# A change to a kernel

A Trainium2 kernel in Tile for eight cores. Each change is traced through the code before it is run; then its result is given, and at the end why.

## The inputs

From the reference program:

~~~python
kernel_name = 'mk_conv_preact_d2_conv_nhwc768_r2_94e408'
~~~

The reference program's inputs, by name, type and shape, before any split over the cores:

~~~text
x: bfloat16 [4, 32, 32, 384]
L0_conv_in_proj_w: bfloat16 [384, 384]
L0_conv_conv_w: bfloat16 [192, 1, 3, 3]
L0_conv_conv_b: bfloat16 [192]
L0_conv_x_proj_w: bfloat16 [4, 56, 192]
L0_conv_dt_projs_w: bfloat16 [4, 192, 24]
L0_conv_dt_projs_b: bfloat16 [4, 192]
L0_conv_A_logs: bfloat16 [768, 16]
L0_conv_Ds: bfloat16 [768]
L0_conv_out_norm_g: bfloat16 [192]
L0_conv_out_norm_b: bfloat16 [192]
L0_conv_out_proj_w: bfloat16 [384, 192]
L1_conv_w_qkv: bfloat16 [384, 1152]
L1_conv_b_qkv: bfloat16 [1152]
L1_conv_w_proj: bfloat16 [384, 384]
L1_conv_b_proj: bfloat16 [384]
L1_conv_rel_pos_h: bfloat16 [95, 32]
L1_conv_rel_pos_w: bfloat16 [95, 32]
~~~

## The kernel

This version passes the check below. Parts that the changes do not touch are left out, as marked.

~~~python
import ml_dtypes
import numpy as np
import concourse.bass as bass
import concourse.tile as tile
from concourse import mybir
from concourse.libnrt import PhysicalAddress, logical_to_physical_core_id
from concourse.replica_groups import get_dma_mask_from_physical
F32 = mybir.dt.float32
BF = mybir.dt.bfloat16
AF = mybir.ActivationFunctionType
ALU = mybir.AluOpType
AX = mybir.AxisListType
PSUM = bass.MemoryType.PSUM
GROUPS = [list(range(8))]
def input_shard_spec():
    return {
        "x": (("core_a", "core_b"), None, None, None),
        "L0_conv_dt_projs_w": (None, "hbm", None),
        "L0_conv_dt_projs_b": (None, "hbm"),
    }
def _np_consts():
    bf = ml_dtypes.bfloat16
    c = {}
    c["ident"] = np.eye(128, dtype=np.float32).astype(bf)
    w = np.zeros((128, 184), np.float32)
    for p in range(128):
        w[p, 88 + p // 16] = 1.0
    c["sel"] = w.astype(bf)
    e = np.zeros((96, 1536), np.float32)
    e[np.arange(1536) // 16, np.arange(1536)] = 1.0
    c["spread"] = e.astype(bf)
    g = np.zeros((384, 32), np.float32)
    g[np.arange(384), np.arange(384) // 12] = 1.0
    c["grp"] = (g / 12).astype(np.float32).reshape(3, 128, 32).transpose(1, 0, 2).copy()
    c["grpt"] = g.T.copy()
    e = -np.ones((96, 2, 96), np.float32)
    e[np.arange(96), 0, np.arange(96)] = 191.0
    c["cen"] = e.astype(bf)
    c["zero"] = np.zeros((128, 512), np.float32).astype(bf)
    t = np.arange(1024, dtype=np.float32)
    freqs = (1.0 / np.float32(10000.0) ** (np.arange(0, 32, 4, dtype=np.float32)[:8] / np.float32(32))).astype(np.float32)
    f = np.concatenate([(t % 32)[:, None] * freqs[None], np.floor(t / 32)[:, None] * freqs[None]], -1)
    cosf, sinf = np.cos(f), np.sin(f)
    p = np.arange(128) % 32
    sgn = np.where(p % 2 == 0, -1.0, 1.0)[:, None]
    co = cosf[:, p // 2].T
    si = sinf[:, p // 2].T * sgn
    sc = np.float32(32 ** -0.5)
    c["ropeq"] = np.stack([co, si], 1).astype(bf)
    c["ropek"] = np.stack([co * sc, si * sc], 1).astype(bf)
    ks = np.zeros((4, 128, 1024), np.float32)
    tt = np.arange(1024)
    for h in range(4):
        a, b, m = ((h + 1) % 4) * 32, ((h + 2) % 4) * 32, ((h + 3) % 4) * 32
        ks[h, a + tt // 32, tt] = 1.0
        ks[h, b + tt % 32, tt] = 1.0
        ks[h, m, tt] = 1.0
    c["kstat"] = ks.astype(bf)
    return c
def kernel(tc, ins, outs):
    nc = tc.nc
    out = outs[0]
    V, S, G, T, Y = nc.vector, nc.scalar, nc.gpsimd, nc.tensor, nc.sync
    consts = {k: nc.inline_tensor(v, name=f"c_{k}") for k, v in _np_consts().items()}
    pid = nc.partition_id()
    half = pid % 2
    other = (pid + 1) % 2
    from contextlib import ExitStack
    with ExitStack() as es:
        P = es.enter_context(tc.tile_pool(name="pers", bufs=1))
        W = es.enter_context(tc.tile_pool(name="work", bufs=2))
        esC = ExitStack()
        C = esC.enter_context(tc.tile_pool(name="scanp", bufs=1))
        esA = ExitStack()
        A = esA.enter_context(tc.tile_pool(name="pa", bufs=1))
        PS = es.enter_context(tc.tile_pool(name="ps", bufs=1, space=PSUM))
        bigs = {}
        def big_pool(name, bufs):
            if "es" in bigs:
                bigs["es"].close()
            bigs["es"] = ExitStack()
            bigs["pool"] = bigs["es"].enter_context(tc.tile_pool(name=name, bufs=1, space=PSUM, reuse_waits="tile"))
            bigs["bufs"] = bufs
        big_pool("ps_a", 2)
        es.callback(lambda: bigs["es"].close())
        def big(name):
            return bigs["pool"].tile([128, 1024], F32, name=name, tag="big", bufs=bigs["bufs"])
        def small(name):
            return PS.tile([128, 512], F32, name=name, tag="small", bufs=3)
        def opst(name):
            return PS.tile([128, 512], F32, name=name, tag="ops", bufs=1)
        def mm(o, l, r, start=True, stop=True):
            return T.matmul(o, l, r, start=start, stop=stop)
        xtok = A.tile([128, 8, 384], BF, name="xtok")
# ... lines 95 to 97 left out
        ident = P.tile([128, 128], BF, name="ident")
        S.dma_start(out=ident[:], in_=consts["ident"][:])
        grp = P.tile([128, 3, 32], F32, name="grp")
        S.dma_start(out=grp[:], in_=consts["grp"][:])
        grpt = P.tile([32, 384], F32, name="grpt")
        S.dma_start(out=grpt[:], in_=consts["grpt"][:])
        w1 = A.tile([96, 2, 2, 384], BF, name="w1")
        wi = ins["L0_conv_in_proj_w"].rearrange("(g h p) c -> h p g c", g=2, h=2)
        cw = A.tile([96, 2, 9], BF, name="cw")
        cwv = ins["L0_conv_conv_w"].rearrange("d a y x -> d (a y x)")
        vecs = P.tile([96, 3, 2], BF, name="vecs")
        xpw = A.tile([112, 2, 2, 96], BF, name="xpw")
        xpv = ins["L0_conv_x_proj_w"].rearrange("k c d -> (k c) d").rearrange("(q m) d -> m q d", q=2)
        xpd = A.tile([24, 2, 4, 96], BF, name="xpd")
        wo = C.tile([128, 3, 2, 96], BF, name="wo")
        wov = ins["L0_conv_out_proj_w"].rearrange("(i p) d -> p i d", p=128)
        hs = ((0, half), (1, other))
        def vec_load(q, nm):
            for s, hv in hs:
                Y.dma_start(out=vecs[:, q, s:s + 1], in_=ins[nm].rearrange("(d o) -> d o", o=1)[bass.ds(hv * 96, 96), :])
        for s, hv in hs:
            Y.dma_start(out=w1[:, s, :, :], in_=wi[bass.ds(hv, 1), :, :, :])
        for s, hv in hs:
            Y.dma_start(out=cw[:, s, :], in_=cwv[bass.ds(hv * 96, 96), :])
        dtw = A.tile([96, 4, 24], BF, name="dtw")
        Y.dma_start(out=dtw[:], in_=ins["L0_conv_dt_projs_w"].rearrange("k d r -> d k r"))
        for s, hv in hs:
            Y.dma_start(out=xpd[:, s, :, :], in_=ins["L0_conv_x_proj_w"].rearrange("k c d -> c k d")[0:24, :, bass.ds(hv * 96, 96)])
        for s, hv in hs:
            Y.dma_start(out=xpw[:, :, s, :], in_=xpv[:, :, bass.ds(hv * 96, 96)])
        vec_load(0, "L0_conv_conv_b")
        dtb = A.tile([96, 4], BF, name="dtb")
        Y.dma_start(out=dtb[:], in_=ins["L0_conv_dt_projs_b"].rearrange("k d -> d k"))
        alog = A.tile([12, 4, 128], BF, name="alog")
        av = ins["L0_conv_A_logs"].rearrange("r n -> (r n)").rearrange("(k h j p) -> h j k p", k=4, h=2, j=12)
        Y.dma_start(out=alog[:], in_=av[bass.ds(half, 1), :, :, :])
        dsk = A.tile([96, 4], BF, name="dsk")
        dsv = ins["L0_conv_Ds"].rearrange("(k d) -> d k", k=4)
        Y.dma_start(out=dsk[:], in_=dsv[bass.ds(half * 96, 96), :])
        for s, hv in hs:
            Y.dma_start(out=wo[:, :, s, :], in_=wov[:, :, bass.ds(hv * 96, 96)])
        sel = P.tile([128, 184], BF, name="sel")
        S.dma_start(out=sel[:], in_=consts["sel"][:])
        mhalf = P.tile([128, 8], F32, name="mhalf")
        G.memset(mhalf[:], -0.5)
        pad = A.tile([96, 2, 34, 34], BF, name="pad")
        G.memset(pad[:], 0.0)
        def group_stats(bs, fill=None, work=(), work2=(), work3=()):
            mv = W.tile([128, 3, 2], F32, name="mv")
            for i in range(3):
                V.bn_aggr(mv[:, i, :], bs[:, i, :, :])
            m2 = W.tile([128, 3, 1], F32, name="m2")
            V.tensor_tensor(m2[:], mv[:, :, 0:1], mv[:, :, 0:1], ALU.mult)
            V.tensor_tensor(mv[:, :, 1:2], mv[:, :, 1:2], m2[:], ALU.add)
            gp = opst("gp")
            for i in range(3):
                mm(gp[0:32, 0:2], grp[:, i, :], mv[:, i, :], start=(i == 0), stop=(i == 2))
            for f in work:
                f()
            if fill is not None:
                warm(3, fill)
            gs = W.tile([32, 4], F32, name="gs")
            V.tensor_copy(gs[:, 0:2], gp[0:32, 0:2])
            V.tensor_tensor(gs[:, 2:3], gs[:, 0:1], gs[:, 0:1], ALU.mult)
            V.scalar_tensor_tensor(gs[:, 3:4], gs[:, 1:2], 1e-5, gs[:, 2:3], ALU.add, ALU.subtract)
            G.tensor_tensor(gs[:, 1:2], gs[:, 3:4], mhalf[0:32, 0:1], ALU.pow)
            for f in work2:
                f()
            if fill is not None:
                warm(3, fill)
            V.scalar_tensor_tensor(gs[:, 2:3], gs[:, 0:1], -1.0, gs[:, 1:2], ALU.mult, ALU.mult)
            gb = opst("gb")
            for i in range(3):
                mm(gb[:, 2 * i:2 * i + 2], grpt[:, i * 128:(i + 1) * 128], gs[:, 1:3])
            for f in work3:
                f()
            if fill is not None:
                warm(2, fill)
            rs = W.tile([128, 3, 2], F32, name="rs")
            V.tensor_copy(rs[:], gb[:, 0:6].rearrange("p (a b) -> p a b", a=3))
            return rs
        xT = P.tile([128, 3, 1024], BF, name="xT")
        bs0 = W.tile([128, 3, 2, 6], F32, name="bs")
# ... lines 181 to 187 left out
        H2 = (slice(0, 512), slice(512, 1024))
        xn = A.tile([128, 3, 1024], BF, name="xn")
        def warm(n, src):
            for _ in range(n):
                pt = small("warm")
                mm(pt[:], ident[:], src)
        w1T = A.tile([128, 3, 2, 2, 96], BF, name="w1T")
        dg = A.tile([96, 2, 9, 96], BF, name="dg")
        dtT = A.tile([24, 4, 96], BF, name="dtT")
        MT = A.tile([96, 2, 4, 96], BF, name="MT")
        xpB = C.tile([96, 2, 4, 8, 16], BF, name="xpB")
        xpC = C.tile([96, 2, 4, 8, 16], BF, name="xpC")
        Acol = C.tile([128, 48], F32, name="Acol")
        dsum = A.tile([96, 1], F32, name="dsum")
        dsd = C.tile([96, 96], BF, name="dsd")
        cwf = A.tile([96, 9], F32, name="cwf")
        perm = P.tile([128, 128], BF, name="perm")
        woT = P.tile([96, 2, 384], BF, name="woT")
        def tr_w1(c):
            pt = small("w1t")
            for g in range(4):
                mm(pt[:, g * 96:(g + 1) * 96], w1[:, g // 2, g % 2, c * 128:(c + 1) * 128], ident[0:96, 0:96])
            S.copy(w1T[:, c, :, :, :], pt[:, 0:384].rearrange("p (a b c) -> p a b c", a=2, b=2))
        def diag(s):
            G.tensor_tensor(dg[:, s, :, :], ident[0:96, 0:96].unsqueeze(1).broadcast_to([96, 9, 96]),
                            cw[:, s, :].unsqueeze(2).broadcast_to([96, 9, 96]), ALU.mult)
        def tr_dt():
            pt = small("dtt")
            for k in range(4):
                mm(pt[0:24, k * 96:(k + 1) * 96], dtw[:, k, :], ident[0:96, 0:96])
            S.copy(dtT[:], pt[0:24, 0:384].rearrange("p (k d) -> p k d", k=4))
        def tr_mt(s):
            pt = small("mt")
            for k in range(4):
                mm(pt[0:96, k * 96:(k + 1) * 96], xpd[:, s, k, :], dtT[:, k, :])
            S.copy(MT[:, s, :, :], pt[0:96, 0:384].rearrange("p (k d) -> p k d", k=4))
        def tr_bc(s):
            pt = small("xpt")
            for q in range(2):
                mm(pt[0:96, q * 112:(q + 1) * 112], xpw[:, q, s, :], ident[0:112, 0:112])
            pv = pt[0:96, 0:224].rearrange("p (k c) -> p k c", k=4)
            S.copy(xpB[:, s, :, :, :], pv[:, :, 24:40].unsqueeze(2).broadcast_to([96, 4, 8, 16]))
            S.copy(xpC[:, s, :, :, :], pv[:, :, 40:56].unsqueeze(2).broadcast_to([96, 4, 8, 16]))
        def tr_a():
            pt = small("alt")
            for k in range(4):
                mm(pt[:, 12 * k:12 * k + 12], alog[:, k, :], ident[0:12, 0:12])
            V.tensor_scalar(Acol[:], pt[:, 0:48], 80.0, None, ALU.min)
        xc = C.tile([96, 2, 1024], BF, name="xc")
        xcc = C.tile([96, 2, 1024], BF, name="xcc")
        gsz = P.tile([96, 2, 1024], BF, name="gsz")
        bsz = P.tile([96, 2, 1024], BF, name="bsz")
        delta = C.tile([96, 4, 1024], BF, name="delta")
        du = C.tile([96, 4, 1024], BF, name="du")
        Br, Cr = {}, {}
        def in_proj(s, g, n):
            pt = small(f"ip{g}")
            for c in range(3):
                mm(pt[0:96, :], w1T[:, c, s, g, :], xn[:, c, H2[n]], start=(c == 0), stop=(c == 2))
            return pt
        def bc_rep(k, which, p, eng):
            src = xc if k % 2 == 0 else xcc
            wt, store = ((xpB, Br), (xpC, Cr))[which]
            if p == 0 and k % 2 == 0:
                store[k // 2] = C.tile([128, 2, 2, 512], BF, name="BC"[which] + "r", bufs=2)
            pt = (small if k < 2 else opst)(f"bc{k}")
            for s in range(2):
                mm(pt[:], wt[:, s, k, :, :].rearrange("p a b -> p (a b)"), src[:, s, p::2], start=(s == 0), stop=(s == 1))
            if eng is S:
                S.copy(store[k // 2][:, k % 2, p, :], pt[:])
            else:
                V.tensor_copy(store[k // 2][:, k % 2, p, :], pt[:])
        E = mybir.EngineType
        with tc.manual_schedule(engines={E.Activation, E.DVE, E.PE, E.Pool}):
# ... lines 262 to 281 left out
            acc = A.tile([96, 16, 32], F32, name="acc")
            for tp in range(9):
                dy, dx = tp // 3, tp % 3
                src = pad[:, 1, 16 + dy:32 + dy, dx:dx + 32]
                if tp == 0:
                    V.tensor_scalar(acc[:], src, cwf[:, 0:1], None, ALU.mult)
                else:
                    V.scalar_tensor_tensor(acc[:], src, cwf[:, tp:tp + 1], acc[:], ALU.mult, ALU.add)
            def xcc_copy(s):
                V.tensor_copy(xcc[:, s, :].rearrange("p (w h) -> p w h", w=32), xc[:, s, :].rearrange("p (h w) -> p w h", w=32))
            for s, n in ((0, 0), (0, 1), (1, 0)):
                pt = small(f"cv{s}")
                for tp in range(9):
                    dy, dx = tp // 3, tp % 3
                    mm(pt[0:96, :], dg[:, s, tp, :], pad[:, s, 16 * n + dy:16 * n + dy + 16, dx:dx + 32], start=(tp == 0), stop=(tp == 8))
                S.activation(xc[:, s, H2[n]], pt[0:96, :], AF.Silu, bias=vecs[:, 0, s:s + 1])
                if s == 0:
                    tr_bc(n)
            S.activation(xc[:, 1, H2[1]], acc[:].rearrange("p a b -> p (a b)"), AF.Silu, bias=vecs[:, 0, 1:2])
            xcc_copy(0)
            tr_a()
            zp = [in_proj(0, 1, n) for n in range(2)]
            xcc_copy(1)
            V.tensor_copy(gsz[:, 0, H2[0]], zp[0][0:96, :])
            def dt_proj(k):
                src = xc if k % 2 == 0 else xcc
                pt = big(f"dt{k}")
                for p in range(2):
                    for s in range(2):
                        mm(pt[0:96, H2[p]], MT[:, s, k, :], src[:, s, p::2], start=(s == 0), stop=(s == 1))
                S.activation(delta[:, k, :], pt[0:96, :], AF.Softplus, bias=dtb[:, k:k + 1])
            def du_mul(k):
                src = xc if k % 2 == 0 else xcc
                (V if k < 1 else G).tensor_tensor(du[:, k, :].rearrange("p (t m) -> p t m", t=2), delta[:, k, :].rearrange("p (t m) -> p t m", t=2),
                                                   src[:, 0, :].rearrange("p (m t) -> p t m", t=2), ALU.mult)
            dt_proj(0)
            dt_proj(1)
            V.tensor_reduce(dsum[:], dsk[:], AX.X, ALU.add)
            V.tensor_scalar(dsd[:], ident[0:96, 0:96], dsum[:, 0:1], None, ALU.mult)
            du_mul(0)
            du_mul(1)
            bc_rep(0, 0, 0, V)
            V.tensor_copy(gsz[:, 0, H2[1]], zp[1][0:96, :])
            bc_rep(0, 0, 1, V)
            dt_proj(2)
# ... lines 327 to 331 left out
            for n in range(2):
                pt = in_proj(1, 1, n)
                V.tensor_copy(gsz[:, 1, H2[n]], pt[0:96, :])
            for p in range(2):
                bc_rep(0, 1, p, V)
            du_mul(2)
            du_mul(3)
        wq = P.tile([128, 3, 1152], BF, name="wq")
        bq = P.tile([128, 2, 6], BF, name="bq")
        wp = P.tile([128, 3, 384], BF, name="wp")
        ropeq = P.tile([128, 2, 512], BF, name="ropeq")
        ropek = P.tile([128, 2, 1024], BF, name="ropek")
        kext = P.tile([128, 12, 1024], BF, name="kext")
        relp = P.tile([64, 2, 4, 32], BF, name="relp")
        bvc = P.tile([128, 3], BF, name="bvc")
        bpr = P.tile([1, 384], BF, name="bpr")
        qext = P.tile([128, 12, 512], BF, name="qext")
        wqs = P.tile([128, 3, 2, 128], BF, name="wqs")
        cen = P.tile([96, 2, 96], BF, name="cen")
        def const_loads():
            D = Y.dma_start
# ... lines 353 to 355 left out
            yield
            D(out=cen[:], in_=consts["cen"][:])
            D(out=wp[:], in_=ins["L1_conv_w_proj"].rearrange("(i p) m -> p i m", p=128))
            yield
# ... lines 360 to 362 left out
            D(out=bq[:, 0, :], in_=bqv[0:768].rearrange("(i p) -> p i", p=128))
            for two in range(2):
                D(out=bq[two:128:2, 1, :], in_=bqv[0:768].rearrange("(i p t) -> t p i", p=64, t=2)[1 - two])
            yield
            D(out=bvc[:], in_=bqv[768:1152].rearrange("(i p) -> p i", p=128))
            D(out=bpr[:], in_=ins["L1_conv_b_proj"].rearrange("(o c) -> o c", o=1))
            yield
            for r in range(4):
                D(out=relp[0:47, 0, r, :], in_=ins["L1_conv_rel_pos_h"][bass.ds(half * 16, 47), :])
                D(out=relp[0:63, 1, r, :], in_=ins["L1_conv_rel_pos_w"][0:63, :])
                if r % 2:
                    yield
            D(out=ropeq[:], in_=consts["ropeq"][:, :, bass.ds(half * 512, 512)])
            yield
            for a in range(2):
                D(out=ropek[:, a, :], in_=consts["ropek"][:, a, :])
                yield
            for hd in range(12):
                D(out=kext[:, hd, :], in_=consts["kstat"][hd % 4])
                yield
                if hd % 2:
                    D(out=qext[:, hd - 1, :], in_=consts["zero"][:])
                    D(out=qext[:, hd, :], in_=consts["zero"][:])
                    yield
        one1 = P.tile([1, 128], BF, name="one1")
        G.memset(one1[:], 1.0)
        onec = P.tile([96, 1], BF, name="onec")
        G.memset(onec[:], 1.0)
        bpv = P.tile([1, 384], BF, name="bpv")
        rt = P.tile([128, 128], BF, name="rt")
        def side_work():
            for s in range(2):
                pt = opst("wot")
                for i in range(3):
                    mm(pt[0:96, i * 128:(i + 1) * 128], wo[:, i, s, :], ident[:])
                S.copy(woT[:, s, :], pt[0:96, 0:384])
                yield
            pt = opst("relt")
            mm(pt[:, 0:47], relp[0:47, 0, :, :].rearrange("p a b -> p (a b)"), ident[0:47, 0:47])
            mm(pt[:, 64:127], relp[0:63, 1, :, :].rearrange("p a b -> p (a b)"), ident[0:63, 0:63])
            S.copy(rt[:, 0:47], pt[:, 0:47])
            S.copy(rt[:, 64:127], pt[:, 64:127])
            yield
            pt = opst("bpv_ps")
            for i in range(3):
                mm(pt[0:1, 0:384], bvc[:, i:i + 1], wp[:, i, :], start=(i == 0), stop=False)
            mm(pt[0:1, 0:384], one1[:, 0:1], bpr[:], start=False, stop=True)
            S.copy(bpv[:], pt[0:1, 0:384])
            yield
        def wqs_work():
            for i in range(3):
                wv = wq[:, i, 0:768].rearrange("p (b c m t) -> p b c m t", b=2, c=3, t=2)
                ws = wqs[:, i, :, :].rearrange("p b (m t) -> p b m t", t=2)
                for t in range(2):
                    S.copy(ws[:, :, :, t], wv[:, :, 0, :, 1 - t])
                yield
        def gate_work():
            for s in range(2):
                S.activation(gsz[:, s, :], gsz[:, s, :], AF.Silu)
            for s in range(2):
                S.activation(bsz[:, s, :], gsz[:, s, :], AF.Identity, scale=gcol[:, 2 + s:3 + s])
                S.activation(gsz[:, s, :], gsz[:, s, :], AF.Identity, scale=gcol[:, s:s + 1])
        gcol = C.tile([96, 4], F32, name="gcol")
        spread = C.tile([96, 1536], BF, name="spread")
        Y.dma_start(out=spread[:], in_=consts["spread"][:])
        hb = [C.tile([128, 2, 514], BF, name=f"hb{i}") for i in range(3)]
        for t_ in hb:
            G.memset(t_[:, :, 0:1], 0.0)
            G.memset(t_[:, :, 513:514], 0.0)
        one16 = C.tile([16, 96], BF, name="one16")
        G.memset(one16[:], 1.0)
        yy = P.tile([96, 2, 512], BF, name="yy")
        scr = P.tile([1, 1], F32, name="scr")
        big_pool("ps_b", 1)
        yps = [bigs["pool"].tile([128, 512], F32, name=f"yps{p}") for p in range(2)]
        for p in range(2):
            mm(yps[p][0:96, :], dsd[:], xc[:, 0, p::2], start=True, stop=False)
        def y_acc(k, p, lhs, rhs, stop=False):
            if k % 2 == 0:
                mm(yps[p][0:96, :], lhs, rhs, start=False, stop=stop)
                return
            rv = rhs.rearrange("p (a b h) -> p b h a", a=16, b=2)
            yv = [t_[0:96, :].rearrange("p (h q a) -> p q h a", h=16, q=2) for t_ in yps]
            for b in range(2):
                mm(yv[b][:, p, :, :], lhs, rv[:, b, :, :], start=False, stop=stop)
        esA.close()
        esW = ExitStack()
        WA = esW.enter_context(tc.tile_pool(name="wa", bufs=2, reuse_waits="tile"))
        side, wside, loads = side_work(), wqs_work(), const_loads()
        E = mybir.EngineType
        NB = 24
        st = {}
        def where(b):
            dr, j = b // 12, b % 12
            F, L = (0, 1) if dr == 0 else (1, 0)
            return dr, j, F, L
        def load(b, part=None):
            dr, j, F, L = where(b)
            if part == 1:
                r = slice(8 * j, 8 * j + 8)
                Y.dma_start(out=st[b]["dur"][:], in_=du[r, 2 * dr:2 * dr + 2, :].unsqueeze(1).broadcast_to([8, 16, 2, 1024]))
                return
            dtr = WA.tile([128, 2, 1024], BF, name="dtr", bufs=2)
            dur = WA.tile([128, 2, 1024], BF, name="dur", bufs=2)
            r = slice(8 * j, 8 * j + 8)
            for t_, src in ((dtr, delta), (dur, du))[:1 if part == 0 else 2]:
                Y.dma_start(out=t_[:], in_=src[r, 2 * dr:2 * dr + 2, :].unsqueeze(1).broadcast_to([8, 16, 2, 1024]))
            st[b] = dict(dtr=dtr, dur=dur)
        def decay(b):
# ... lines 472 to 477 left out
            a = WA.tile([128, 2, 2, 512], BF, name="a", bufs=3)
            ap = WA.tile([128, 2, 512], F32, name="ap", bufs=3)
# ... lines 480 to 486 left out
        def inject(b):
            dr, j, F, L = where(b)
            d = st[b]
            db = WA.tile([128, 2, 2, 512], BF, name="db", bufs=3)
            dv = d["dur"][:].rearrange("p t (a m) -> p t a m", a=2)
            for t in range(2):
                (V if b == 0 or (b == 1 and t == 0) else G).tensor_tensor(db[:, t, :, :], dv[:, t, :, :], Br[dr][:, t, :, :], ALU.mult)
            d.update(db=db)
        def fold(b):
            dr, j, F, L = where(b)
            d = st[b]
            t1 = WA.tile([128, 2, 512], BF, name="t1", bufs=2)
            V.tensor_tensor(t1[:], d["a"][:, :, L, :], d["db"][:, :, F, :], ALU.mult)
            bps = []
            for t in range(2):
                bp = small("bp")
                mm(bp[:], ident[:], t1[:, t, :], start=True, stop=False)
                mm(bp[:], ident[:], d["db"][:, t, L, :], start=False, stop=True)
                bps.append(bp)
            d["bp"] = bps
        def cross(b):
            dr, j, F, L = where(b)
            d = st[b]
            cfa = WA.tile([128, 2, 512], BF, name="cfa", bufs=2)
            if b % 3 == 2 and b < NB - 2:
                for t, e in ((0, V), (1, G)):
                    e.tensor_tensor(cfa[:, t, :], d["a"][:, t, F, :], Cr[dr][:, t, F, :], ALU.mult)
            else:
                V.tensor_tensor(cfa[:], d["a"][:, :, F, :], Cr[dr][:, :, F, :], ALU.mult)
            d["cfa"] = cfa
        def scan(b):
            dr, j, F, L = where(b)
            d = st[b]
            h = hb[b % 3]
            for t in range(2):
                o, x0, x1_ = h[:, t, 1:513], d["ap"][:, t, :], d["bp"][t][:]
                if dr == 0:
                    V.tensor_tensor_scan(o, x0, x1_, 0.0, ALU.mult, ALU.add)
                else:
                    V.tensor_tensor_scan(o[:, ::-1], x0[:, ::-1], x1_[:, ::-1], 0.0, ALU.mult, ALU.add)
        def emit_y(b):
            dr, j, F, L = where(b)
# ... lines 529 to 531 left out
            g1 = WA.tile([128, 2, 512], BF, name="g1", bufs=2)
            g2 = WA.tile([128, 2, 512], BF, name="g2", bufs=2)
            V.tensor_tensor(g1[:], h[:, :, 1:513], Cr[dr][:, :, L, :], ALU.mult)
            V.tensor_tensor(g2[:], d["cfa"][:], h[:, :, pv_], ALU.mult)
            w = sel[:, 88 - 8 * j:184 - 8 * j]
            end = b == NB - 1
            for t, q, gg in ((1, L, g1), (1, F, g2), (0, L, g1), (0, F, g2)) if end else ((1, L, g1), (0, L, g1), (1, F, g2), (0, F, g2)):
                y_acc(2 * dr + t, q, w, gg[:, t, :], stop=end and t == 0)
                if end and t == 0:
                    (S.copy if q == L else V.tensor_copy)(yy[:, q, :], yps[q][0:96, :])
            if end:
                S.activation(scr[:], mhalf[0:1, 0:1], AF.Exp)
        dct = {}
        def direct_a(k):
            F = k // 2
            cb = WA.tile([16, 512], BF, name="cb", bufs=1)
            V.tensor_tensor(cb[:], Br[k // 2][0:16, k % 2, F, :], Cr[k // 2][0:16, k % 2, F, :], ALU.mult)
            dct[k] = opst("cb_ps")
            mm(dct[k][0:96, :], one16[:], cb[:])
        def direct_b(k):
            F = k // 2
            tm = WA.tile([96, 512], BF, name="tm", bufs=1)
            V.tensor_tensor(tm[:], dct[k][0:96, :], du[:, k, H2[F]], ALU.mult)
            y_acc(k, F, ident[0:96, 0:96], tm[:])
        with tc.manual_schedule(engines={E.Activation, E.DVE, E.PE, E.SP, E.Pool}):
            load(0, 0)
            load(1, 0)
# ... lines 559 to 569 left out
            for b in range(NB):
# ... lines 571 to 577 left out
                if b == 1:
                    for s in range(2):
                        G.tensor_scalar(gcol[:, s:s + 1], vecs[:, 1, s:s + 1], 1.0 / 192, None, ALU.mult)
                        G.tensor_copy(gcol[:, 2 + s:3 + s], vecs[:, 2, s:s + 1])
                scan(b)
# ... lines 583 to 593 left out
                else:
                    next(side, None)
                if b in (14, 15, 16):
                    next(wside)
                if b == NB - 2:
                    gate_work()
            for _ in side:
                pass
            for _ in loads:
                pass
        esW.close()
        esC.close()
        big_pool("ps_c", 2)
        B = es.enter_context(tc.tile_pool(name="pb", bufs=1, reuse_waits="tile"))
        WB = es.enter_context(tc.tile_pool(name="wb", bufs=2, reuse_waits="tile"))
        vext = B.tile([128, 8, 12, 33], BF, name="vext")
        G.memset(vext[:, :, :, 32:33], 1.0)
        yo = B.tile([96, 2, 512], BF, name="yo")
        with tc.collective(replica_groups=GROUPS, shared_outs=[yo[:]], sems=1) as cc:
            for arm in tc.SwitchCoreId([mybir.EngineType.Pool], n=128):
                l = arm.logical
                d = logical_to_physical_core_id(l ^ 1, arm.node_id_4, trn_type="TRN2")
                pa = PhysicalAddress.from_phys(d)
                mask = get_dma_mask_from_physical(arm.pa.phys, d)
                cc.remote_dma(yo[:], yy[:], remote_sem=cc.sems[0], pid=pa.pnc, routing_id=pa.rid, dma_engine_mask=mask)
                cc.wait_inc(cc.sems[0], bin(mask).count("1"), acquire=[yo[:]])
        man = tc.manual_schedule(engines={E.Activation, E.DVE, E.PE, E.Pool, E.SP})
        man.__enter__()
        bdh = B.tile([128, 16, 4, 32], BF, name="bdh")
        bdw = B.tile([128, 32, 4, 32], BF, name="bdw")
        V.memset(bdh[:], 0.0)
        V.memset(bdw[:], 0.0)
        def rel_diag(hh, which):
            r = slice(32 * hh, 32 * hh + 32)
            dst, n, o, blk = ((bdh, 16, 31, (hh + 1) % 4), (bdw, 32, 64 + 31, (hh + 2) % 4))[which]
            b = rt[r, o:o + 1]
            V.tensor_copy(dst[r, :, blk, :], bass.AP(b.tensor, b.offset, [b.ap[0], [1, n], [-1, 32]]))
        rel_jobs = [lambda hh=hh, w=w: rel_diag(hh, w) for hh in range(4) for w in range(2)]
        x1 = B.tile([128, 3, 1024], BF, name="x1")
        x1q = B.tile([128, 3, 512], BF, name="x1q")
        bs1 = W.tile([128, 3, 2, 6], F32, name="bs")
        yg = B.tile([96, 2, 1024], BF, name="yg")
        yc = B.tile([96, 2, 1024], BF, name="yc")
        sq = B.tile([96, 2, 1024], BF, name="sq")
        def tok(t_, n):
            return t_[:, :, n * 256:(n + 1) * 256].rearrange("c p m -> c m p")
        ycp = [big(f"yc{n}") for n in range(2)]
        for n in range(2):
            for s in range(2):
                mm(ycp[n][0:96, H2[s]], cen[:, s, :], tok(yy, n), start=True, stop=False)
        warm(2, xT[:, 2, H2[1]])
        for n in range(2):
            for s in range(2):
                mm(ycp[n][0:96, H2[s]], cen[:, 1 - s, :], tok(yo, n), start=False, stop=True)
        vp = opst("vp")
        rp = None
        rstb = []
        xps_ = {}
        def x1_base(n, i):
            xps_[n, i] = (x1b[:, H2[i]] if i < 2 else opst("x1o")[:]) if n else small("x1p")[:]
            mm(xps_[n, i], ident[:], xT[:, i, H2[n]], start=True, stop=False)
            for s in range(2):
                mm(xps_[n, i], woT[:, s, i * 128:(i + 1) * 128], bsz[:, s, H2[n]], start=False, stop=False)
        def x1_gate(n, i):
            for s in range(2):
                mm(xps_[n, i], woT[:, s, i * 128:(i + 1) * 128], yg[:, s, H2[n]], start=False, stop=(s == 1))
        def x1_evac(n, i):
            S.copy(x1[:, i, H2[n]], xps_[n, i])
        for n in range(2):
            for s in range(2):
                S.activation(sq[:, s, H2[n]], ycp[n][0:96, H2[s]], AF.Square, scale=1.0 / 192)
            for i in range(4):
                for s in range(2):
                    c0 = n * 512 + i * 128
                    mm(vp[:, 4 * n + i:4 * n + i + 1], sq[:, s, c0:c0 + 128], onec[:], start=(s == 0), stop=(s == 1))
            rstd = W.tile([128, 4], F32, name="rstd")
            V.tensor_scalar(rstd[:], vp[:, 4 * n:4 * n + 4], 1.0 / 192, 1e-5, ALU.mult, ALU.add)
            rb = W.tile([128, 4], BF, name="rstb")
            G.tensor_tensor(rb[:], rstd[:], mhalf[:, 0:4], ALU.pow)
            rstb.append(rb)
            for s in range(2):
                V.tensor_tensor(yc[:, s, H2[n]], ycp[n][0:96, H2[s]], gsz[:, s, H2[n]], ALU.mult)
            if n == 0:
                x1_base(0, 0)
# ... lines 678 to 680 left out
        for n in range(2):
# ... lines 682 to 687 left out
            for s in range(2):
                V.tensor_tensor(yg[:, s, H2[n]], yc[:, s, H2[n]], rp[0:96, H2[n]], ALU.mult)
        x1_base(1, 2)
        for n in range(2):
            for i in range(3):
                x1_gate(n, i)
        for n in range(2):
            for i in range(3):
                V.bn_stats(bs1[:, i, n, :], xps_[n, i])
                if n == 0:
                    x1_evac(n, i)
        for i in range(3):
            x1_evac(1, i)
        warm(4, xT[:, 2, H2[1]])
        rs1 = group_stats(bs1, xT[:, 2, H2[1]], rel_jobs[:3], rel_jobs[3:5], rel_jobs[5:])
        x2 = B.tile([128, 3, 1024], BF, name="x2")
        x2q = B.tile([128, 3, 512], BF, name="x2q")
        for i in range(3):
            V.tensor_scalar(x2q[:, i, :], x1[:, i, bass.ds(half * 512, 512)], rs1[:, i, 0:1], rs1[:, i, 1:2], ALU.mult, ALU.add)
        for i in range(3):
            V.tensor_scalar(x2[:, i, H2[0]], x1[:, i, H2[0]], rs1[:, i, 0:1], rs1[:, i, 1:2], ALU.mult, ALU.add)
            S.activation(x2[:, i, H2[1]], x1[:, i, H2[1]], AF.Identity, scale=rs1[:, i, 0:1], bias=rs1[:, i, 1:2])
        G.tensor_copy(x1q[:], x1[:, :, bass.ds(half * 512, 512)])
        def qkv_group(g):
            def proj(a, w, x):
                pt = small("qk")
                for i in range(3):
                    mm(pt[:], w[:, i, :], x[:, i, :], start=(i == 0), stop=(i == 2))
                return pt
            def rope(n, w, b, x, tab, first):
                o = WB.tile([128, n], BF, name=f"m{n}0"), WB.tile([128, n], BF, name=f"m{n}1")
                for c0 in range(0, n, 512):
                    r = slice(c0, c0 + 512)
                    p0 = proj(0, wq[:, :, w:w + 128], x[:, :, r])
                    if g == 0:
                        V.scalar_tensor_tensor(o[0][:, r], p0[:], bq[:, 0, b:b + 1], tab[:, 0, r], ALU.add, ALU.mult)
                        p1 = proj(0, wqs[:, :, b // 3, :], x[:, :, r])
                        V.scalar_tensor_tensor(o[1][:, r], p1[:], bq[:, 1, b:b + 1], tab[:, 1, r], ALU.add, ALU.mult)
                        yield o
                    else:
                        e = WB.tile([128, 512], BF, name="raw")
                        S.activation(e[:], p0[:], AF.Identity, bias=bq[:, 0, b:b + 1])
                        yield o
                        p1 = small("qks")
                        mm(p1[:], perm[:], e[:])
                        V.tensor_tensor(o[0][:, r], e[:], tab[:, 0, r], ALU.mult)
                        V.tensor_tensor(o[1][:, r], p1[:], tab[:, 1, r], ALU.mult)
                        yield o
            for qm in rope(512, g * 128, g, x2q, ropeq, True):
                yield
            qst = WB.tile([128, 3, 512], BF, name="qst")
            V.tensor_tensor(qst[:, 0, :], qm[0][:], qm[1][:], ALU.add)
            for hh in range(4):
                r = slice(32 * hh, 32 * hh + 32)
                if g == 0:
                    G.tensor_copy(qext[r, hh, :], qst[r, 0, :])
                else:
                    G.dma_start(out=qext[r, 4 * g + hh, :], in_=qst[r, 0, :])
            yield
            def rel_send(part, hs_):
                for hh in hs_:
                    r = slice(32 * hh, 32 * hh + 32)
                    Y.dma_start(out=qext[r, 4 * g + (hh - part) % 4, :], in_=qst[r, part, :])
            def rel_h():
                rh = (small if g else opst)("rh")
                for h in range(16):
                    mm(rh[:, h * 32:(h + 1) * 32], bdh[:, h, :, :].rearrange("p a b -> p (a b)"), qst[:, 0, h * 32:(h + 1) * 32])
                if g:
                    S.copy(qst[:, 1, :], rh[:])
                return rh
            def rel_w(rh):
# ... lines 759 to 763 left out
                if g:
                    S.copy(qst[:, 2, :].rearrange("p (h w) -> p w h", w=32), rv)
                    return
                for hh in range(4):
                    r = slice(32 * ((hh + 1) % 4), 32 * ((hh + 1) % 4) + 32)
                    S.copy(qext[r, hh, :], rh[r, 0:512])
                    r = slice(32 * ((hh + 2) % 4), 32 * ((hh + 2) % 4) + 32)
                    S.copy(qext[r, hh, :].rearrange("p (h w) -> p w h", w=32), rv[r])
            for t, km in enumerate(rope(1024, 384 + g * 128, 3 + g, x2, ropek, False)):
                if g == 0 and t == 1:
                    rel_w(rel_h())
# ... lines 775 to 778 left out
                    rel_send(1, (0, 1))
                elif g and t == 2:
                    rel_send(1, (2, 3))
                yield
            for hh in range(4):
                r = slice(32 * hh, 32 * hh + 32)
                eng = V if hh == 0 or (g == 0 and hh == 1) else G
                eng.tensor_tensor(kext[r, 4 * g + hh, :], km[0][r, :], km[1][r, :], ALU.add)
            if g == 0:
                return
            rel_send(2, (0, 1))
            yield
            rel_send(2, (2, 3))
            yield
        def v_work():
            for tk in range(8):
                pt = small("vps")
                for i in range(3):
                    mm(pt[:, 0:384], x2[:, i, tk * 128:(tk + 1) * 128], wq[:, i, 768:1152], start=(i == 0), stop=(i == 2))
                S.copy(vext[:, tk, :, 0:32], pt[:, 0:384].rearrange("p (h d) -> p h d", h=12))
                yield
        for _ in qkv_group(0):
            pass
        vw = v_work()
        CH = [(0, 2), (2, 1), (3, 1)]
        steps = []
        for g, c in ((0, 0), (0, 2), (1, 0), (2, 0), (1, 2)):
            steps += [[(4 * g + h, c), (4 * g + h, c + 1)] for h in range(4)]
        steps += [[(hd, q), (hd + 1, q)] for q in (2, 3) for hd in (8, 10)]
        NS = len(steps)
        every = [B.tile([128, 8, n, 384], BF, name=f"every{c}") for c, (_, n) in enumerate(CH)]
        fin = [B.tile([128, n, 384], BF, name=f"fin{c}") for c, (_, n) in enumerate(CH)]
        osu = B.tile([128, 4, 12, 33], F32, name="osu")
        oTs = B.tile([128, 3, 4, 128], BF, name="oTs")
        prs = {}
        def row_max(s, i):
            hd, qt = steps[s][i]
            pt = big("sqk")
            for u in range(2):
                mm(pt[:, u * 512:(u + 1) * 512], qext[:, hd, qt * 128:(qt + 1) * 128], kext[:, hd, u * 512:(u + 1) * 512])
            mx = WB.tile([128, 1], BF, name="mx", bufs=6)
            V.tensor_reduce(mx[:], pt[:], AX.X, ALU.max, negate=True)
            mr = 32 * ((hd + 3) % 4)
            Y.dma_start(out=qext[mr:mr + 1, hd, qt * 128:(qt + 1) * 128], in_=mx[:])
        def expo(s, j):
            (h0, q0), (h1, q1) = steps[s]
            if j == 0:
                prs[s] = WB.tile([128, 8, 256], BF, name="pr", bufs=3)
            pt = small("sps")
            for u in range(2):
                kt = slice((2 * j + u) * 128, (2 * j + u + 1) * 128)
                if h0 == h1:
                    mm(pt[:, u * 256:(u + 1) * 256], kext[:, h0, kt], qext[:, h0, q0 * 128:q0 * 128 + 256])
                else:
                    for v, (hd, qt) in enumerate(steps[s]):
                        mm(pt[:, u * 256 + v * 128:u * 256 + v * 128 + 128], kext[:, hd, kt], qext[:, hd, qt * 128:qt * 128 + 128])
            S.activation(prs[s][:, 2 * j:2 * j + 2, :], pt[:].rearrange("p (a b) -> p a b", a=2), AF.Exp)
        ops_t = {}
        def pv(s, i):
            (h0, q0), (h1, q1) = steps[s]
            if i == 0:
                ops_t[s] = opst("ops")
            hd = steps[s][i][0]
            for kt in range(8):
                mm(ops_t[s][:, i * 33:(i + 1) * 33], prs[s][:, kt, i * 128:(i + 1) * 128], vext[:, kt, hd, :], start=(kt == 0), stop=(kt == 7))
            if i == 1:
                S.copy(osu[:, q0:q1 + 1, h0:h1 + 1, :].rearrange("p q h d -> p (q h) d") if h0 != h1 else osu[:, q0:q1 + 1, h0, :],
                       ops_t[s][:, 0:66].rearrange("p (a b) -> p a b", a=2))
        ov = out.rearrange("b h w c -> (b h w) c").rearrange("(r a p) c -> p r a c", r=8, p=128)
        def norm(q0, n, g, fast=False):
            hs_ = slice(4 * g, 4 * g + 4)
            rc = WB.tile([128, n, 4, 1], F32, name="rc")
            V.reciprocal(rc[:], osu[:, q0:q0 + n, hs_, 32:33])
            if not fast:
                yield
            osb = WB.tile([128, n, 128], BF, name="osb")
            V.tensor_tensor(osb[:].rearrange("p a (h d) -> p a h d", h=4), osu[:, q0:q0 + n, hs_, 0:32], rc[:].broadcast_to([128, n, 4, 32]), ALU.mult)
            yield
            if not fast:
                yield
            pt = small("oT")
            for a in range(n):
                mm(pt[:, a * 128:(a + 1) * 128], osb[:, a, :], ident[:])
            (V.tensor_copy if fast else S.copy)(oTs[:, g, q0:q0 + n, :].rearrange("p a b -> p (a b)"), pt[:, 0:n * 128])
            yield
        fps = {}
        def proj_base(qt):
            fps[qt] = (small if qt < 2 else big)("fp")
            mm(fps[qt][:, 0:384], one1[:], bpv[:], start=True, stop=False)
            for i in range(3):
                mm(fps[qt][:, i * 128:(i + 1) * 128], x1q[:, i, qt * 128:(qt + 1) * 128], ident[:], start=False, stop=False)
            for g in range(2):
                mm(fps[qt][:, 0:384], oTs[:, g, qt, :], wp[:, g, :], start=False, stop=False)
        def bases():
            for qt in (2, 3):
                proj_base(qt)
                yield
        def proj_end(c, a):
            qt = CH[c][0] + a
            mm(fps[qt][:, 0:384], oTs[:, 2, qt, :], wp[:, 2, :], start=False, stop=True)
            (V.tensor_copy if c == 1 else S.copy)(fin[c][:, a, :], fps[qt][:, 0:384])
        def send(c):
            with tc.collective(replica_groups=GROUPS, shared_outs=[every[c][:]], sems=1, stream=f"gather{c}") as cc:
                for arm in tc.SwitchCoreId([mybir.EngineType.Pool], n=128):
                    l = arm.logical
                    r = l % 8
                    phys = [logical_to_physical_core_id(l - r + i, arm.node_id_4, trn_type="TRN2") for i in range(8)]
                    if r:
                        pa = PhysicalAddress.from_phys(phys[0])
                        mask = get_dma_mask_from_physical(arm.pa.phys, phys[0])
                        cc.remote_dma(every[c][:, r, :, :], fin[c][:], remote_sem=cc.sems[0], pid=pa.pnc, routing_id=pa.rid, dma_engine_mask=mask)
                    else:
                        cc.wait_entry_barrier(synchronizes=[every[c][:]])
                        n = sum(bin(get_dma_mask_from_physical(phys[i], phys[0])).count("1") for i in range(1, 8))
                        cc.wait_inc(cc.sems[0], n, acquire=[every[c][:]])
        def write(c):
            a0, n = CH[c]
            last = c == len(CH) - 1
            Y.dma_start(out=ov[:, 0, a0:a0 + n, :], in_=fin[c][:])
            for a in range(n):
                for i, (r0, r1) in enumerate(((1, 5), (5, 8))):
                    (S if last and i else Y).dma_start(out=ov[:, r0:r1, a0 + a, :], in_=every[c][:, r0:r1, a, :])
        def finish():
            yield from norm(0, 2, 2)
            for a in range(2):
                proj_base(a)
                yield
                proj_end(0, a)
            send(0)
        def hold(n, g_):
            for _ in range(n):
                yield
            yield from g_
        def chain(*gens):
            for g_ in gens:
                yield from g_
        sched = {0: lambda: qkv_group(1), 4: lambda: qkv_group(2), 8: lambda: chain(norm(0, 2, 0), norm(2, 2, 0)),
                 13: lambda: norm(0, 2, 1), 16: lambda: hold(1, finish()), 20: lambda: hold(1, chain(norm(2, 2, 1, True), bases())), 23: lambda: norm(2, 1, 2, True)}
        side = vw
        for s in range(-2, NS):
            if s in sched:
                for _ in side:
                    pass
                side = sched[s]()
            if s in (8, 9, 10):
                G.memset(every[s - 8][:, 1:8, :, :], 0.0)
            if s == NS - 2:
                write(0)
            for i in range(2):
                if s + 2 < NS:
                    row_max(s + 2, i)
                if 0 <= s:
                    expo(s, 2 * i)
                    expo(s, 2 * i + 1)
                if s >= 1:
                    pv(s - 1, i)
                next(side, None)
                if s < 0:
                    next(side, None)
        for _ in side:
# ... lines 939 to 942 left out
        send(1)
        for _ in norm(3, 1, 2, True):
            pass
        proj_end(2, 0)
# ... lines 947 to 951 left out
~~~

## The check

Each version is built for the chip and then run in the instruction-level simulator with its race detector on. The run must end, and the outputs must be finite and agree with the reference within bounds. A version can fail by a data race, a semaphore race, a deadlock, NaN or inf, wrong values, a read of memory that it has not written, or a refusal by the build. The simulator fills memory that was never written with NaN and refuses most reads of bytes that still belong to an earlier tile. Tile gives a tile its slot at its first write; tiles of one tag take their slots in the order in which the code first writes them, while other ready work may be reordered; a deadlock over slots is found when the kernel is built. The race detector takes semaphore waits and drains, with what follows from them, as order. Queue order serves between TensorE's matmuls and transposes, except in the row-tile case below; on another engine it does not order a compute instruction's write after an earlier compute instruction's read, whatever the distance. It also counts as data races, when nothing orders them, two engines on one PSUM bank and 32-partition quadrant, reads included; two matmuls from different row tiles of one tiling mode into one bank and quadrant; and two Pool instructions in which different Q7 cores both read or both write the same 16 partitions, the cores being counted from each operand's start partition. A wait on an engine's compute instruction covers its earlier compute instructions. Most reads of SBUF or PSUM bytes last written under another tensor's name are refused, padding included.

## Change 1, to the kernel above

~~~diff
--- before.py
+++ after.py
@@ -47,7 +47,9 @@
     si = sinf[:, p // 2].T * sgn
     sc = np.float32(32 ** -0.5)
     c["ropeq"] = np.stack([co, si], 1).astype(bf)
-    c["ropek"] = np.stack([co * sc, si * sc], 1).astype(bf)
+    own = [np.arange(1024), np.r_[512:1024, 0:512]]
+    rk = np.stack([co * sc, si * sc], 1)
+    c["ropek"] = np.stack([rk[:, :, o] for o in own]).astype(bf)
     ks = np.zeros((4, 128, 1024), np.float32)
     tt = np.arange(1024)
     for h in range(4):
@@ -55,7 +57,7 @@
         ks[h, a + tt // 32, tt] = 1.0
         ks[h, b + tt % 32, tt] = 1.0
         ks[h, m, tt] = 1.0
-    c["kstat"] = ks.astype(bf)
+    c["kstat"] = np.stack([ks[:, :, o] for o in own]).astype(bf)
     return c
 def kernel(tc, ins, outs):
     nc = tc.nc
@@ -375,10 +377,10 @@
             D(out=ropeq[:], in_=consts["ropeq"][:, :, bass.ds(half * 512, 512)])
             yield
             for a in range(2):
-                D(out=ropek[:, a, :], in_=consts["ropek"][:, a, :])
+                D(out=ropek[:, a, :], in_=consts["ropek"][bass.ds(half, 1), :, a, :])
                 yield
             for hd in range(12):
-                D(out=kext[:, hd, :], in_=consts["kstat"][hd % 4])
+                D(out=kext[:, hd, :], in_=consts["kstat"][bass.ds(half, 1), hd % 4, :, :])
                 yield
                 if hd % 2:
                     D(out=qext[:, hd - 1, :], in_=consts["zero"][:])
@@ -606,8 +608,9 @@
         big_pool("ps_c", 2)
         B = es.enter_context(tc.tile_pool(name="pb", bufs=1, reuse_waits="tile"))
         WB = es.enter_context(tc.tile_pool(name="wb", bufs=2, reuse_waits="tile"))
-        vext = B.tile([128, 8, 12, 33], BF, name="vext")
-        G.memset(vext[:, :, :, 32:33], 1.0)
+        vo = B.tile([128, 4, 12, 33], BF, name="vo")
+        vx = B.tile([128, 4, 12, 33], BF, name="vx")
+        G.memset(vo[:, :, :, 32:33], 1.0)
         yo = B.tile([96, 2, 512], BF, name="yo")
         with tc.collective(replica_groups=GROUPS, shared_outs=[yo[:]], sems=1) as cc:
             for arm in tc.SwitchCoreId([mybir.EngineType.Pool], n=128):
@@ -701,12 +704,9 @@
         warm(4, xT[:, 2, H2[1]])
         rs1 = group_stats(bs1, xT[:, 2, H2[1]], rel_jobs[:3], rel_jobs[3:5], rel_jobs[5:])
         x2 = B.tile([128, 3, 1024], BF, name="x2")
-        x2q = B.tile([128, 3, 512], BF, name="x2q")
         for i in range(3):
-            V.tensor_scalar(x2q[:, i, :], x1[:, i, bass.ds(half * 512, 512)], rs1[:, i, 0:1], rs1[:, i, 1:2], ALU.mult, ALU.add)
-        for i in range(3):
-            V.tensor_scalar(x2[:, i, H2[0]], x1[:, i, H2[0]], rs1[:, i, 0:1], rs1[:, i, 1:2], ALU.mult, ALU.add)
-            S.activation(x2[:, i, H2[1]], x1[:, i, H2[1]], AF.Identity, scale=rs1[:, i, 0:1], bias=rs1[:, i, 1:2])
+            V.tensor_scalar(x2[:, i, H2[0]], x1[:, i, bass.ds(half * 512, 512)], rs1[:, i, 0:1], rs1[:, i, 1:2], ALU.mult, ALU.add)
+            S.activation(x2[:, i, H2[1]], x1[:, i, bass.ds(other * 512, 512)], AF.Identity, scale=rs1[:, i, 0:1], bias=rs1[:, i, 1:2])
         G.tensor_copy(x1q[:], x1[:, :, bass.ds(half * 512, 512)])
         def qkv_group(g):
             def proj(a, w, x):
@@ -733,7 +733,7 @@
                         V.tensor_tensor(o[0][:, r], e[:], tab[:, 0, r], ALU.mult)
                         V.tensor_tensor(o[1][:, r], p1[:], tab[:, 1, r], ALU.mult)
                         yield o
-            for qm in rope(512, g * 128, g, x2q, ropeq, True):
+            for qm in rope(512, g * 128, g, x2, ropeq, True):
                 yield
             qst = WB.tile([128, 3, 512], BF, name="qst")
             V.tensor_tensor(qst[:, 0, :], qm[0][:], qm[1][:], ALU.add)
@@ -791,12 +791,21 @@
             rel_send(2, (2, 3))
             yield
         def v_work():
-            for tk in range(8):
+            for tk in range(4):
                 pt = small("vps")
                 for i in range(3):
                     mm(pt[:, 0:384], x2[:, i, tk * 128:(tk + 1) * 128], wq[:, i, 768:1152], start=(i == 0), stop=(i == 2))
-                S.copy(vext[:, tk, :, 0:32], pt[:, 0:384].rearrange("p (h d) -> p h d", h=12))
-                yield
+                S.copy(vo[:, tk, :, 0:32], pt[:, 0:384].rearrange("p (h d) -> p h d", h=12))
+                yield
+        def pair_send(dst, src):
+            with tc.collective(replica_groups=GROUPS, shared_outs=[dst[:]], sems=1) as cc:
+                for arm in tc.SwitchCoreId([mybir.EngineType.Pool], n=128):
+                    l = arm.logical
+                    d = logical_to_physical_core_id(l ^ 1, arm.node_id_4, trn_type="TRN2")
+                    pa = PhysicalAddress.from_phys(d)
+                    mask = get_dma_mask_from_physical(arm.pa.phys, d)
+                    cc.remote_dma(dst[:], src[:], remote_sem=cc.sems[0], pid=pa.pnc, routing_id=pa.rid, dma_engine_mask=mask)
+                    cc.wait_inc(cc.sems[0], bin(mask).count("1"), acquire=[dst[:]])
         for _ in qkv_group(0):
             pass
         vw = v_work()
@@ -840,7 +849,7 @@
                 ops_t[s] = opst("ops")
             hd = steps[s][i][0]
             for kt in range(8):
-                mm(ops_t[s][:, i * 33:(i + 1) * 33], prs[s][:, kt, i * 128:(i + 1) * 128], vext[:, kt, hd, :], start=(kt == 0), stop=(kt == 7))
+                mm(ops_t[s][:, i * 33:(i + 1) * 33], prs[s][:, kt, i * 128:(i + 1) * 128], (vo, vx)[kt // 4][:, kt % 4, hd, :], start=(kt == 0), stop=(kt == 7))
             if i == 1:
                 S.copy(osu[:, q0:q1 + 1, h0:h1 + 1, :].rearrange("p q h d -> p (q h) d") if h0 != h1 else osu[:, q0:q1 + 1, h0, :],
                        ops_t[s][:, 0:66].rearrange("p (a b) -> p a b", a=2))
@@ -920,6 +929,8 @@
                 for _ in side:
                     pass
                 side = sched[s]()
+            if s == -1:
+                pair_send(vx, vo)
             if s in (8, 9, 10):
                 G.memset(every[s - 8][:, 1:8, :, :], 0.0)
             if s == NS - 2:
~~~

### Trace

1. The diff, hunk by hunk.
 - `_np_consts`: `ropek` becomes (2,128,2,1024) and `kstat` (2,4,128,1024), with a leading index for token order.
 - `const_loads`: both loads select with `bass.ds(half, 1)`, into `ropek` and `kext`.
 - `vext` becomes `vo` and `vx`, each [128,4,12,33]; the ones memset goes to `vo` only.
 - `x2q` is removed; `x2` is filled own half first, by V and S, through run-time offsets into `x1`.
 - The query `rope` reads `x2` in place of `x2q`.
 - `v_work` makes 4 tiles; the new `pair_send` sends through a collective with one semaphore.
 - `pv` selects `(vo, vx)[kt // 4][:, kt % 4, ...]`.
 - The loop calls `pair_send(vx, vo)` at s = -1.

2. Constants. `rk` is the stack of [128,1024] arrays on axis 1, so (128,2,1024). `rk[:, :, o]` permutes tokens: identity for half 0, 512..1023 then 0..511 for half 1. The same `o` permutes the last axis of `ks`. Column 0 of half 1 is token 512 in both tables, and column 512 is token 0. The cast to bf16 happens after the permutation, so the values are unchanged.

3. Are the load shapes legal? `consts["ropek"][bass.ds(half, 1), :, a, :]` is [1,128,1024] against `ropek[:, a, :]`, [128,1024]. `consts["kstat"][bass.ds(half, 1), hd % 4, :, :]` is [1,128,1024] against `kext[:, hd, :]`. The unit leading dimension has the form of `av[bass.ds(half, 1), :, :, :]`, [1,12,4,128] into `alog` [12,4,128], and that builds. The unit dimension is on the DRAM side, and the SBUF side still takes its partitions from dim 0. The Trainium skill says the DMA split ignores size-1 dims, so 128 rows remain. The highest index is 1 of 2. `half` on the SP queue is already used for `relp`. Closed, although some of `const_loads` is left out.

4. `x2`. On core half = 1: V writes `x2[:, i, 0:512]` from `x1` tokens 512..1023, and S writes `x2[:, i, 512:1024]` from `bass.ds(other * 512, 512)`, with other = 0, tokens 0..511. On half = 0 the two are straight. The offsets 0 and 512 plus 512 stay within 1024. Can S read `x1` early? `x1` comes from `x1_evac`, `S.copy` throughout, on the same engine. Every `x1_evac` stands before these reads, and Tile records the read-after-write and sets its wait; a run-time offset can touch only columns already copied in program order. `rs1` comes from V by `group_stats`, with a tracked wait to S. A run-time start on ScalarE is legal for SBUF: bf16 at a multiple of 1024 bytes is element-aligned. `other` is an expression of `pid`, lowered to registers of the engine that uses it.

5. Queries. `rope(512, g * 128, g, x2, ropeq, True)` has one trip, c0 = 0, r = 0:512, which is the own half. `ropeq` is loaded at `half * 512`, and `relp` at `half * 16` rows, also own. `x1q` for the residual still uses `half * 512`. Everything on the query side agrees. `x2q` has no other printed reader; the left-out lines of `qkv_group` are not shown.

6. Keys. The key `rope` covers c0 = 0 and 512 of `x2`, so key column m is the token `own[half][m]`; `tab` is `ropek` in that order. Are the position rows consistent? `kstat` puts a one at row a + tt//32 and b + tt%32 for token tt, then permutes columns, so column 0 on half 1 has row a + 16: token 512. `rel_diag` indexes absolute key rows within the partition axis, untouched by a column permutation. Softmax sums over keys, and the row maximum does not depend on order. The key side holds.

7. Values. kt = 0 reads `vo[:, 0]`, own tokens 0..127; kt = 3 reads `vo[:, 3]`; kt = 4 reads `vx[:, 0]`; kt = 7 reads `vx[:, 3]`. `kext` column tile 4 is the first 128 tokens of the other half. The peer, l ^ 1, has the other `half`, and its `vo[:, 0]` holds exactly those tokens. Do the two share an image? `ov` splits eight ranks into 512 tokens each, so ranks 2k and 2k+1 form one 1024-token image, as the `yy`/`yo` exchange also requires. The peer computes from the same weights.

8. Is `vo` complete when sent? s = -2: i = 0 gives two `next(side)` calls (one plain, one for s < 0), i = 1 two more. The four calls run tk = 0, 1, 2, 3. At s = -1 `pair_send` follows, no key of `sched` being -1. The source is thus written in code order in full: columns 0:32 by S, column 32 by the Pool memset. Tile records both as writers of `vo[:]`, so the send waits for them. Bytes are disjoint between the memset and the copies. The ones column of `vx` arrives in the transfer, so `vx` needs no memset.

9. Who writes `vx` before its first read? Only the peer's `cc.remote_dma(dst[:], src[:], ...)`. The wait is `cc.wait_inc(cc.sems[0], bin(mask).count("1"), acquire=[dst[:]])`, one increment per engine in the mask. The first `vx` read is in `pv(0, 0)`, run at s = 1, with `vx` acquired at s = -1: PE is ordered behind the Pool wait by the tracked write. Could the peer write before earlier tiles at that address are finished? `shared_outs=[dst[:]]` declares the destination, and each arm sends and waits exactly as for `yo`, which also has no prior local write; `wait_entry_barrier` is explicit only where an arm sends nothing. No later write touches `vo` or `vx`.

10. Can the semaphore be confused with the `yo` collective, as both use the default stream? Each has its own context and its own `cc.sems`, and Pool passes the `yo` wait before it reaches this one. Both arms wait for exactly the count sent to them. The builder's sharing of semaphores between contexts is not printed, so some doubt remains.

11. Deadlock? Pool blocks at s = -1 until the peer sends. The peer's send needs four S copies, which need PE and `small` slots released by V and S; none depends on Pool work issued later. `qkv_group(1)` Pool work starts at s = 1. Both cores reach the same point, so no cycle forms.

12. Space and banks: `vext` was 8·12·33·2 = 6336 bytes; `vo` + `vx` are 2·3168 = 6336; `x2q` frees 3072. PSUM tags are unchanged. `pv` still makes 8 matmuls into one accumulation with start at kt = 0 and stop at kt = 7.

13. Weighing: no fault was met. The riskiest new access is the PE read of `vx`, closed by `acquire=[dst[:]]` after the full count, with the source complete after four `next(side)` calls. The key order is consistent across `x2`, `ropek`, `kstat` and `vo`/`vx`. The residual risk is the second default-stream collective inside the manual schedule. A pass is forecast.

Verdict before the run: it passes the check (chance of passing: 80 in 100).

### Result

The version failed with a semaphore race.

~~~text
concourse.bass_interp.WorkerRaceCondition: Worker process crashed during simulation: 1 (exit code 1), 2 (exit code 1), 3 (exit code 1), 4 (exit code 1), 5 (exit code 1), 6 (exit code 1), 7 (exit code 1), 8 (exit code 1)
Worker 1 raised bass_rust.SemaphoreRace: core 7 (I-2235) increments semaphore 255:monotonic_255 from 18 to 20 and is ordered neither after Pool (I-1663)'s wait for it >= 16 nor after core 0 (I-1652) (incremented it to 2), core 5 (I-1652) (incremented it to 4), core 2 (I-1652) (incremented it to 6), core 7 (I-1652) (incremented it to 8), core 6 (I-1652) (incremented it to 10), core 1 (I-1652) (incremented it to 12), core 4 (I-1652) (incremented it to 14), core 3 (I-1652) (incremented it to 16), which that wait counted: on hardware it may land first and be what that wait saw instead.
(The other workers' errors are in this exception's `raised`, and on stderr.)
~~~

## Trying a fix

On core 1, semaphore 255 had reached 16 through eight increments of 2, one from each core's I-1652, which Pool's I-1663 awaits. Core 7's I-2235 then adds 2, from 18 to 20. Sixteen from all eight cores fits a collective's entry round, not the data count of the pair exchange. The `yo` collective and the new `pair_send` are the two printed ones without `stream=`, so `pair_send` likely starts a second round on the same counter. Between them only pairs `l ^ 1` exchange data; that orders core 7 neither behind core 1's wait nor behind all eight first increments on core 1. The default-stream line in `pair_send` set it off. The repair must separate the rounds. A stream of its own does so, as each gather has; an added global barrier would only bring more traffic.

~~~diff
--- before.py
+++ after.py
@@ -799,5 +799,5 @@
                 yield
         def pair_send(dst, src):
-            with tc.collective(replica_groups=GROUPS, shared_outs=[dst[:]], sems=1) as cc:
+            with tc.collective(replica_groups=GROUPS, shared_outs=[dst[:]], sems=1, stream="values") as cc:
                 for arm in tc.SwitchCoreId([mybir.EngineType.Pool], n=128):
                     l = arm.logical
~~~

With stream `values`, the entry round of `pair_send` should count on its own semaphore, so no second-round increment can reach the `yo` wait. The kernel uses `gather0` to `gather2` in the same way. No tile grows and the order of instructions stays. The remaining risks are one more stream's semaphores and a later fault in the reordered keys, values or the acquire of `vx`, which the first failure may have hidden. The traced token order agrees, so a pass is likely. Chance of passing: 84 in 100.

The patched version passed the check.

The pass confirms that a stream of its own for `pair_send` removes the reported race, and no second fault showed; the patched version was not run on a chip. The patch cures the mixing and keeps the whole change, with no barrier added. The try's "would only bring more traffic" is false: a barrier on a counter of its own would also order the two rounds. The try's "core 1" is not supported either: the message numbers its workers 1 to 8 and its cores 0 to 7, so Worker 1 need not be core 1. No other printed collective shares a stream.

## Why change 1 failed

The rule comes from the message: an increment that the wait did not count must be ordered after the wait, or after the increments that the wait counted. In the passing kernel `yo` was the only printed collective on the default stream, so no printed second round could reach its counter.

On a chip only the checker objects, likely because all the work from `yo` to s = -1 separates the two signals; the message itself warns that hardware may differ, and no run on a chip settles it (not run).

The trace in hindsight. Step 10 went wrong. It asked the right question, "as both use the default stream", but closed it with "Each has its own context and its own `cc.sems`", looking at the data semaphore and not at the entry count. It then assumed "Pool passes the `yo` wait before it reaches this one": `cc.wait_inc` only declares a gain and holds no engine by default, and even a passed local wait for the pair's data would order this core behind its peer alone, not behind the entry waits of the other cores. Step 9 visited `wait_entry_barrier` without asking which counter it uses.

The printed contrast was `stream=f"gather{c}"` in `send`, against none in `pair_send`. The patched version follows `send`.

Step 10's "Both arms wait for exactly the count sent to them" and step 11's "Pool blocks at s = -1 until the peer sends" are false for the same reason: the arms only declare that count. Step 9's "PE is ordered behind the Pool wait" should read that PE's later reads of `vx` wait for the count themselves through `acquire=[dst[:]]`. The buffer counts, 6336 and 3072 bytes, recount correctly.

To carry over. When a change adds a collective, check whether it shares a stream with an earlier one, and whether something orders each core's second entry signal after the receiving core's first entry wait, or after all the signals that this wait counted. An exchange that ties a core only to its pair gives neither order for the other cores.
